# A change to a kernel

A Trainium2 kernel in raw Bass. Each change is traced through the code before it is run; then its result is given, and at the end why.

## The inputs

The reference program's inputs, by name, type and shape:

~~~text
x: float32 [4, 512, 512]
fside_BxSxS_0: float32 [4, 512, 512]
cond_512: float32 [4, 128]
L0_cond_w: float32 [512]
L0_cond_u: float32 [512]
L0_ffn_gate_w: float32 [32, 512]
L0_ffn_bias_corr: float32 [32]
L0_ffn_up_w: float32 [32, 256, 512]
L0_ffn_down_w: float32 [32, 512, 256]
L0_ffn_shared_up_w: float32 [1024, 512]
L0_ffn_shared_down_w: float32 [512, 1024]
~~~

## The kernel

This version passes the check below. Parts that the changes do not touch are left out, as marked.

~~~python
from contextlib import ExitStack
import concourse.bass as bass
from concourse import mybir
from concourse.alu_op_type import AluOpType as ALU
FP = mybir.dt.float32
FR = mybir.dt.float32r
F16 = mybir.dt.float16
I32 = mybir.dt.int32
U32 = mybir.dt.uint32
ACT = mybir.ActivationFunctionType
AX = mybir.AxisListType
B, T, C = 4, 512, 512
NTOK = B * T
TD = 128
E, G, TKG, K, H = 32, 8, 4, 4, 256
EG = E // G
HS = 1024
CAP = 256
SCALE = 2.5
P = 128
NC = C // P
NI = T // P
NJ = HS // P
NH = H // P
NS = CAP // P
SA, SB = CAP // 16, 16
EL = P // SA
NG = E // EL
ROW = C + E
KLIM = 30.0
RAW = 4
def adaln_moe_kernel(nc, xT, kT, xrow, cond, wdec, ubon, gateT, bias, upT, downT, supT, sdownT, out):
    rows = nc.dram_tensor("token_rows", [NTOK, ROW], FP, kind="Internal").ap()
    ctx = ExitStack()
    with ctx:
        def sb(name, shape, dt=FP):
            return ctx.enter_context(nc.sbuf_tensor(name, shape, dt))
        def sem(name):
            return ctx.enter_context(nc.semaphore(name))
        work = sb("work", [P, 16, T])
        kt = [work[:, n, :] for n in (0, 1)]
        er = [work[:, n, :] for n in (2, 3)]
        ek = [work[:, n, :] for n in (4, 5)]
        eu = [work[:, n, :] for n in (6, 7)]
        ekv = [work[:, n, :] for n in (8, 9)]
        dv = [work[:, n, :] for n in (10, 11)]
        nf, nb, df, db = (work[:, n, :] for n in (12, 13, 14, 15))
        raw = work[:, :, :].rearrange("p (s n) t -> p s (n t)", s=RAW)
        pool = sb("flat_or_gathered", [P, RAW * NS * ROW])
        fT = pool[:, 0:2 * NC * T].rearrange("p (b c t) -> p b c t", b=2, c=NC)
        xe = pool[:, :].rearrange("p (s h r) -> p s h r", s=RAW, h=NS)
# ... lines 52 to 54 left out
        UPW = NC * H
        DNW = NH * C
        sup = [sb(f"shared_up{n}", [P, NC, HS], FR) for n in (0, 1)]
        sdn = [sb(f"shared_down{n}", [P, NJ, C], FR) for n in (0, 1)]
        xt = [sb(f"xt{n}", [P, NC, CAP], FR) for n in (0, 1)]
        hr = sb("h_relu", [P, T])
        hq = sb("h_square", [P, 2, T])
        hh = sb("h_hi", [P, 3, T], FR)
        hl = sb("h_lo", [P, 3, T], FR)
        yb = sb("y", [P, 4, C])
        rowb = sb("rows_out", [P, 2, C])
# ... lines 66 to 70 left out
        tf = sb("tf", [P, B])
        tfd = sb("tf_decay", [P, B])
        tfs = sb("tf_scale", [P, B])
        ident = sb("ident", [P, P])
        lower = sb("before", [P, P], F16)
# ... lines 76 to 103 left out
        oa = sb("onehot_a", [P, NI, E, SA], F16)
        ob = sb("onehot_b", [P, NI, E, SB], F16)
        tb1 = eeq[:, :, :].rearrange("p k e -> p (k e)")
        tval = sb("t_val", [P, NS * E])
        tgat = sb("t_gather", [P, NS * E], I32)
        tscat = sb("t_scatter", [P, NS * E], I32)
        tzero = sb("t_zero", [P, NS * E])
        blkbig = sb("t_block", [P, NG, EL, SB])
        dblk = sb("t_diag", [P, NG, SB])
        lsel = sb("t_lhs", [P, NG, 8, SB], F16)
        gi = sb("gather_index", [P, 2, NS], I32)
        si = sb("scatter_index", [P, 2, NS], I32)
        wx = sb("slot_weight", [P, RAW, NS])
        bank = [ctx.enter_context(nc.psum_tensor(f"bank{n}", [P, T], FP)) for n in range(8)]
        acc, ring, misc, idxb = bank[0:4], bank[4:6], bank[6], bank[7]
        ybank, tbank = bank[0:2], bank[6:8]
        s_const, s_gate, s_cond, s_cst = sem("s_const"), sem("s_gate"), sem("s_cond"), sem("s_cst")
        s_tile = [sem("s_tile0"), sem("s_tile1")]
        s_stage = [sem("s_stage0"), sem("s_stage1")]
        s_swh, s_swl = sem("s_shared_hi"), sem("s_shared_lo")
        s_vec = sem("s_vector_chain")
        s_dexp, s_tfe, s_act = sem("s_decay_exp"), sem("s_tf_exp"), sem("s_scalar_chain")
        s_neg, s_dec = sem("s_tf_neg"), sem("s_decay")
        s_clamp, s_ek, s_eu, s_er = sem("s_clamped"), sem("s_ek"), sem("s_eu"), sem("s_er")
        s_ekv, s_du, s_dv = sem("s_ekv"), sem("s_du"), sem("s_dv")
        s_flat, s_fhi, s_flo = sem("s_flat"), sem("s_flat_hi"), sem("s_flat_lo")
        s_full, s_free = sem("s_ring_full"), sem("s_ring_free")
        s_rowe, s_rowd = sem("s_row_copied"), [sem("s_row_stored0"), sem("s_row_stored1")]
        s_lg, s_lgx = sem("s_logits"), sem("s_logits_exp")
# ... lines 133 to 140 left out
        s_raw = [sem(f"s_raw{n}") for n in range(RAW)]
        s_xg = [sem(f"s_gathered{n}") for n in range(RAW)]
        s_uph, s_upl, s_dnh, s_dnl = sem("s_up_hi"), sem("s_up_lo"), sem("s_down_hi"), sem("s_down_lo")
# ... lines 144 to 149 left out
        NT = B * NC
        NROW = NI + NJ
        NCH = 8
        CH = HS
        PER = RAW
        def wait(eng, s, v):
            if not isinstance(v, int) or v > 0:
                eng.wait_ge(s, v)
        def chunk(parts_, q):
            up, dn = parts_
            return up[:, q, :] if q < NC else dn[:, 2 * (q - NC):2 * (q - NC) + 2, :].rearrange("p j c -> p (j c)")
        def staging(q):
            return yb[:, 2 * (q % 2):2 * (q % 2) + 2, :].rearrange("p a c -> p (a c)")
        def turns(eng, step):
            for e in range(-1, PER):
                step(e, e // PER, e % PER)
            with eng.Fori(1, E // PER - 1) as i:
                for u in range(PER):
                    step(i * PER + u, i, u)
            for e in range(E - PER, E + 1):
                step(e, e // PER, e % PER)
        def has(e, d):
            return not isinstance(e, int) or 0 <= e + d < E
        block = ctx.enter_context(nc.Block())
        @block.sync
        def _(sp):
            def load_tile(n):
                b, c = divmod(n, NC)
                if n >= 2:
                    sp.wait_ge(s_dv, n - 1)
                    sp.wait_ge(s_flat, n - 1)
                sp.dma_start(kt[n % 2], kT[c * P:(c + 1) * P, b, :]).then_inc(s_tile[n % 2], 16)
                sp.dma_start(er[n % 2], xT[c * P:(c + 1) * P, b, :]).then_inc(s_tile[n % 2], 16)
            def load_stage(q):
                if q >= 2:
                    sp.wait_ge(s_swl, q - 1)
                src = supT[:, q, :] if q < NC else sdownT[:, 2 * (q - NC):2 * (q - NC) + 2, :].rearrange("p j c -> p (j c)")
                sp.dma_start(staging(q), src).then_inc(s_stage[q % 2], 16)
# ... lines 188 to 192 left out
            sp.dma_start(gate[:, :, :], gateT).then_inc(s_gate, 16)
            sp.dma_start(biasb[:, :], bias.partition_broadcast(P)).then_inc(s_gate, 16)
            for q in range(2):
                load_stage(q)
            q = 2
            for s in range(B + 1):
# ... lines 199 to 207 left out
                    sp.wait_ge(s_zero, 1)
                    sp.dma_start(out[NTOK:NTOK + CAP, :].rearrange("(h p) c -> p h c", h=NS),
                                 hq[:, :, :]).then_inc(s_zst, 16)
                if s == B - 1:
                    sp.wait_ge(s_flat, NT)
                    for e in range(RAW):
                        sp.dma_start(raw[:, e, 0:UPW], upT[e]).then_inc(s_raw[e], 16)
                        sp.dma_start(raw[:, e, UPW:UPW + DNW], downT[e]).then_inc(s_raw[e], 16)
                if s >= 1:
                    for i in range(NI):
                        t = NI * (s - 1) + i
# ... lines 219 to 227 left out
                    t = NI * s - 1
                    sp.wait_ge(s_yx, t + 1)
                    sp.dma_start(out[t * P:(t + 1) * P, :], yb[:, t % 2, :]).then_inc(s_out[t % 2], 16)
            def load_raw(e, u):
                wait(sp, s_upl, e - RAW + 1)
                sp.dma_start(raw[:, u, 0:UPW], upT[e]).then_inc(s_raw[u], 16)
                wait(sp, s_dnl, e - RAW + 1)
                sp.dma_start(raw[:, u, UPW:UPW + DNW], downT[e]).then_inc(s_raw[u], 16)
            with sp.Fori(1, E // RAW) as i:
                for u in range(RAW):
                    sp.wait_ge(s_upl, i * RAW + (u - RAW + 1))
                    sp.dma_start(raw[:, u, 0:UPW], upT[bass.ds(i * RAW + u, 1)].rearrange("o p n -> (o p) n")).then_inc(s_raw[u], 16)
                    sp.wait_ge(s_dnl, i * RAW + (u - RAW + 1))
                    sp.dma_start(raw[:, u, UPW:UPW + DNW], downT[bass.ds(i * RAW + u, 1)].rearrange("o p n -> (o p) n")).then_inc(s_raw[u], 16)
        @block.tensor
        def _(pe):
            def three(dst, lhs, rhs, first, last):
                pe.matmul(dst, lhs[0], rhs[0], start=first, stop=False)
                pe.matmul(dst, lhs[0], rhs[1], start=False, stop=False)
                return pe.matmul(dst, lhs[1], rhs[0], start=False, stop=last)
            def turn_rows(b):
                pe.wait_ge(s_flat, NC * (b + 1))
                if b == 0:
                    pe.wait_ge(s_cst, 1)
                for i in range(NI):
                    m = NROW * b + i
                    wait(pe, s_free, m - 1)
                    for c in range(NC):
                        ins = pe.transpose(ring[m % 2][:, c * P:(c + 1) * P], fT[:, b % 2, c, i * P:(i + 1) * P], ident[:, :])
                    ins.then_inc(s_full, 1)
                if b == 0:
                    pe.wait_ge(s_gate, 32)
# ... lines 260 to 277 left out
            def down(b, j):
                J = NJ * b + j
# ... lines 280 to 308 left out
            def table():
                pe.wait_ge(s_lsel, 1)
                for g in range(NG):
                    ins = pe.matmul(misc[:, 2 * P + g * 2 * EL:2 * P + (g + 1) * 2 * EL],
                                    lsel[:, g, :, :].rearrange("p a b -> p (a b)"), sel[:, :], start=True, stop=True)
                ins.then_inc(s_sel, 1)
            def turn_expert(e, i, u):
                pe.wait_ge(s_xg[u], (i + 1) * 32)
                if isinstance(e, int) and e == 0:
                    pe.wait_ge(s_tab, 1)
                for n in range(2):
                    wait(pe, s_thi, 2 * (e - 1) + n + 1)
                    wait(pe, s_tlo, 2 * (e - 1) + n + 1)
                    for c in (2 * n, 2 * n + 1):
                        for h in range(NS):
                            o = (c % 2) * CAP + h * P
                            ins = pe.transpose(tbank[n][:, o:o + P], xe[:, u, h, c * P:(c + 1) * P], ident[:, :])
                    ins.then_inc(s_tr, 1)
            def expert_weights(u, dn):
                if dn:
                    return [parts[u % 2][:, x, UPW:UPW + DNW].rearrange("p (h c) -> p h c", h=NH) for x in (0, 1)]
                return [parts[u % 2][:, x, 0:UPW].rearrange("p (c h) -> p c h", c=NC) for x in (0, 1)]
            def expert_up(e, u):
                pe.wait_ge(s_tlo, 2 * e + 2)
                pe.wait_ge(s_upl, e + 1)
                pe.wait_ge(s_free, NROW * B + e - 1)
                w = expert_weights(u, False)
                for hb in range(NH):
                    for c in range(NC):
                        ins = three(ring[u % 2][:, hb * CAP:(hb + 1) * CAP], [x[:, c, hb * P:(hb + 1) * P] for x in w],
                                    [x[:, c, :] for x in xt], c == 0, c == NC - 1)
                ins.then_inc(s_full, 1)
            def expert_down(e, u):
                pe.wait_ge(s_ehl, e + 1)
                pe.wait_ge(s_dnl, e + 1)
                w = expert_weights(u, True)
                for h in range(NS):
                    if isinstance(e, int) and e == 0:
                        pe.wait_ge(s_accf, NI * B)
                    wait(pe, s_y, 2 * (e - 1) + h + 1)
                    for hb in range(NH):
                        ins = three(ybank[h][:, :], [x[:, u % 2, hb * CAP + h * P:hb * CAP + (h + 1) * P] for x in (hh, hl)],
                                    [x[:, hb, :] for x in w], hb == 0, hb == NH - 1)
                    ins.then_inc(s_yd, 1)
# ... lines 353 to 369 left out
                        if j == 3:
                            table()
            def step(e, i, u):
                if has(e, 0):
                    expert_up(e, u)
                if has(e, 1):
                    turn_expert(e + 1, i + (u + 1) // PER, (u + 1) % PER)
                if has(e, -1):
                    expert_down(e - 1, (u - 1) % PER)
            turns(pe, step)
        @block.scalar
        def _(act):
            chain = [0]
            def link(ins):
                chain[0] += 1
                ins.then_inc(s_act, 1)
                return chain[0]
            act.wait_ge(s_const, 32)
            act.wait_ge(s_act, link(act.activation(wcol[:, :], wcol[:, :], ACT.Exp)))
            act.activation(wcol[:, :], wcol[:, :], ACT.Exp, scale=-1.0).then_inc(s_dexp, 1)
            act.wait_ge(s_neg, 1)
            act.activation(tf[:, :], tf[:, :], ACT.Exp).then_inc(s_tfe, 1)
            def exps(n):
                act.wait_ge(s_clamp, 2 * n + 1)
                act.activation(ek[n % 2], ek[n % 2], ACT.Exp).then_inc(s_ek, 1)
                act.wait_ge(s_clamp, 2 * n + 2)
                act.activation(eu[n % 2], eu[n % 2], ACT.Exp).then_inc(s_eu, 1)
                act.wait_ge(s_tile[n % 2], 32 * (n // 2 + 1))
                act.wait_ge(s_act, link(act.activation(er[n % 2], er[n % 2], ACT.Exp, scale=-1.0)))
                act.activation(er[n % 2], er[n % 2], ACT.Copy, bias=1.0).then_inc(s_er, 1)
            def flat_high(n):
                b, c = divmod(n, NC)
                act.wait_ge(s_flat, n + 1)
                if b >= 2:
                    act.wait_ge(s_full, NROW * (b - 1))
                act.activation(flat_hi[b % 2][:, c, :], fT[:, b % 2, c, :], ACT.Copy).then_inc(s_fhi, 1)
            def shared_weights_high(q):
                act.wait_ge(s_stage[q % 2], 16 * (q // 2 + 1))
                act.activation(chunk((sup[0], sdn[0]), q), staging(q), ACT.Copy).then_inc(s_swh, 1)
            def post(J):
                b, j = divmod(J, NJ)
                act.wait_ge(s_full, NROW * b + NI + j + 1)
                wait(act, s_sq, J)
                act.activation(hr[:, :], ring[j % 2][:, :], ACT.Relu).then_inc(s_free, 1)
                act.wait_ge(s_free, NROW * b + NI + j + 1)
                wait(act, s_hl, J - 1)
                if J == 0:
                    act.wait_ge(s_zst, 16)
                act.activation(hq[:, J % 2, :], hr[:, :], ACT.Square).then_inc(s_sq, 1)
                act.wait_ge(s_sq, J + 1)
                if J >= 3:
                    last = J - 3
                    if last % NJ == NJ - 1:
                        act.wait_ge(s_acc, NI * (last // NJ + 1))
                    else:
                        act.wait_ge(s_dn, last - last // NJ + 1)
                act.activation(hh[:, J % 3, :], hq[:, J % 2, :], ACT.Copy).then_inc(s_hh, 1)
            def sums_out(b):
                for i in range(NI):
                    t = NI * b + i
                    act.wait_ge(s_acc, t + 1)
                    if t >= 2:
                        act.wait_ge(s_out[t % 2], 16 * (t // 2))
                    else:
                        act.wait_ge(s_swl, NCH)
                    act.activation(yb[:, t % 2, :], acc[i][:, :], ACT.Copy).then_inc(s_accf, 1)
            def rows_out(b):
                for i in range(NI):
                    t = NI * b + i
                    act.wait_ge(s_full, NROW * b + i + 1)
                    if t >= 2:
                        act.wait_ge(s_rowd[t % 2], 16 * (t // 2))
                    elif t == 0:
                        act.wait_ge(s_neg, 1)
                    act.activation(rowb[:, t % 2, :], ring[i % 2][:, :], ACT.Copy).then_inc(s_free, 1)
                    act.wait_ge(s_free, NROW * b + i + 1)
                    act.dma_start(rows[t * P:(t + 1) * P, 0:C], rowb[:, t % 2, :]).then_inc(s_rowd[t % 2], 16)
                act.wait_ge(s_lg, b + 1)
                if b >= 1:
                    act.wait_ge(s_mask, b)
                act.activation(ex[:, :, :].rearrange("p i e -> p (i e)"), misc[:, 0:NI * E], ACT.Exp,
                               scale=-1.0).then_inc(s_lgx, 1)
            def up_high(e, i, u):
                act.wait_ge(s_raw[u], (i + 1) * 32)
                if isinstance(e, int) and e < 2:
                    act.wait_ge(s_full, NROW * (B - 1 + e))
                else:
                    act.wait_ge(s_full, NROW * B + e - 1)
                act.activation(parts[u % 2][:, 0, 0:UPW], raw[:, u, 0:UPW], ACT.Copy).then_inc(s_uph, 1)
            def down_high(e, u):
                if not (isinstance(e, int) and e < 2):
                    act.wait_ge(s_yd, 2 * e - 2)
                act.activation(parts[u % 2][:, 0, UPW:UPW + DNW], raw[:, u, UPW:UPW + DNW], ACT.Copy).then_inc(s_dnh, 1)
            def xt_high(e):
                for n in range(2):
                    act.wait_ge(s_tr, 2 * e + n + 1)
                    if not (isinstance(e, int) and e == 0):
                        act.wait_ge(s_full, NROW * B + e)
                    act.activation(xt[0][:, 2 * n:2 * n + 2, :].rearrange("p c s -> p (c s)"), tbank[n][:, :],
                                   ACT.Copy).then_inc(s_thi, 1)
            def expert_square(e, u):
                act.wait_ge(s_full, NROW * B + e + 1)
                if isinstance(e, int) and e == 0:
                    act.wait_ge(s_sq, NJ * B)
                else:
                    act.wait_ge(s_esq, e)
                act.activation(hr[:, :], ring[u % 2][:, :], ACT.Relu).then_inc(s_free, 1)
                act.wait_ge(s_free, NROW * B + e + 1)
                if isinstance(e, int) and e < 2:
                    act.wait_ge(s_hl, NJ * B)
                else:
                    act.wait_ge(s_ehl, e - 1)
                act.activation(hq[:, u % 2, :], hr[:, :], ACT.Square).then_inc(s_esq, 1)
            def results(e, i, u):
# ... lines 484 to 489 left out
                for h in range(NS):
                    act.wait_ge(s_yd, 2 * e + h + 1)
                    act.activation(yb[:, 2 * (u % 2) + h, :], ybank[h][:, :], ACT.Copy,
                                   scale=wx[:, u, h:h + 1]).then_inc(s_y, 1)
            exps(0)
            for s in range(B + 1):
                for c in range(NC):
# ... lines 497 to 499 left out
                    if s == 0:
                        shared_weights_high(2 * c)
                        shared_weights_high(2 * c + 1)
                    if s >= 1:
                        post(NJ * (s - 1) + 2 * c)
                        post(NJ * (s - 1) + 2 * c + 1)
                    if n < NT:
                        flat_high(n)
                if s >= 1 and s < B:
                    sums_out(s - 1)
                if s < B:
                    rows_out(s)
            def step(e, i, u):
                if has(e, 1):
                    up_high(e + 1, i + (u + 1) // PER, (u + 1) % PER)
                if has(e, 0):
                    down_high(e, u)
                    expert_square(e, u)
                if has(e, 1):
                    xt_high(e + 1)
                if isinstance(e, int) and e == -1:
                    sums_out(B - 1)
                if has(e, -1):
                    results(e - 1, i + (u - 1) // PER, (u - 1) % PER)
            turns(act, step)
        @block.vector
        def _(dve):
            chain = [0]
            def link(ins):
                chain[0] += 1
                ins.then_inc(s_vec, 1)
                return chain[0]
            def tt(o, a, b_, op):
                return link(dve.tensor_tensor(o, a, b_, op))
            def after(n):
                dve.wait_ge(s_vec, n)
            dve.wait_ge(s_cond, 16)
            after(link(dve.tensor_reduce(tf[:, :], rowb[:, 0, :].rearrange("p (b t) -> p b t", b=B), AX.X, ALU.add)))
            dve.tensor_scalar(tf[:, :], tf[:, :], -1.0, 80.0, ALU.mult, ALU.min).then_inc(s_neg, 1)
            def clamp(n):
                dve.wait_ge(s_tile[n % 2], 32 * (n // 2 + 1))
                if n == 0:
                    dve.wait_ge(s_const, 32)
                if n >= 2:
                    dve.wait_ge(s_dv, n - 1)
                dve.tensor_scalar(ek[n % 2], kt[n % 2], KLIM, None, ALU.min).then_inc(s_clamp, 1)
                dve.tensor_scalar(eu[n % 2], kt[n % 2], ucol[:, n % NC:n % NC + 1], KLIM, ALU.add,
                                  ALU.min).then_inc(s_clamp, 1)
            clamp(0)
            dve.wait_ge(s_tfe, 1)
            after(link(dve.tensor_scalar(tf[:, :], tf[:, :], 1.0, None, ALU.add)))
            after(link(dve.reciprocal(tf[:, :], tf[:, :])))
            link(dve.tensor_scalar(tfs[:, :], tf[:, :], 0.2, 0.8, ALU.mult, ALU.add))
            after(link(dve.tensor_scalar(tfd[:, :], tf[:, :], 0.5, 0.5, ALU.mult, ALU.add)))
            dve.wait_ge(s_dexp, 1)
            for b in range(B):
# ... lines 556 to 558 left out
            def wkv(n):
                b, c = divmod(n, NC)
                d = dec[:, b, c:c + 1].to_broadcast([P, T])
                e_, v_ = ek[n % 2], ekv[n % 2]
                after(chain[0])
                dve.wait_ge(s_flat, n) if n else None
                dve.wait_ge(s_ek, n + 1)
                a1 = link(dve.tensor_tensor_scan(df, d, e_, 0.0, ALU.mult, ALU.add))
                a2 = link(dve.tensor_tensor_scan(db[:, ::-1], d, e_[:, ::-1], 0.0, ALU.mult, ALU.add))
                dve.wait_ge(s_ekv, n + 1)
                a3 = link(dve.tensor_tensor_scan(nf, d, v_, 0.0, ALU.mult, ALU.add))
                a4 = link(dve.tensor_tensor_scan(nb[:, ::-1], d, v_[:, ::-1], 0.0, ALU.mult, ALU.add))
                after(a2)
                a5 = tt(df, df, db, ALU.add)
                after(a4)
                a6 = tt(nf, nf, nb, ALU.add)
                dve.wait_ge(s_dv, n + 1)
                after(a5)
                a7 = tt(df, df, eu[n % 2], ALU.add)
                after(a6)
                a8 = tt(nf, nf, dv[n % 2], ALU.add)
                dve.wait_ge(s_er, n + 1)
                after(a7)
                a9 = link(dve.scalar_tensor_tensor(out=df, in0=df, scalar=1e-8, in1=er[n % 2], op0=ALU.max, op1=ALU.mult))
                if n + 1 < NT:
                    clamp(n + 1)
                after(a9)
                a10 = link(dve.reciprocal(df, df))
                if b >= 2:
                    dve.wait_ge(s_flo, NC * (b - 1))
                    dve.wait_ge(s_lg, b - 1)
                after(a10)
                dve.scalar_tensor_tensor(out=fT[:, b % 2, c, :], in0=nf, scalar=tfs[:, b:b + 1], in1=df,
                                         op0=ALU.mult, op1=ALU.mult).then_inc(s_flat, 1)
            def choose(b):
                dve.wait_ge(s_lgx, b + 1)
                if b == 0:
# ... lines 596 to 647 left out
            def place(b):
                dve.wait_ge(s_pos, b + 1)
                if b >= 1:
                    dve.wait_ge(s_idx, b)
                pos = misc[:, P:P + NI * E].rearrange("p (i e) -> p i e", i=NI)
                dve.scalar_tensor_tensor(out=mask[:, :, :], in0=pos, scalar=1.0, in1=mask[:, :, :],
                                         op0=ALU.add, op1=ALU.mult).then_inc(s_pint, 1)
                dve.wait_ge(s_pint, b + 1)
                after(link(dve.tensor_scalar(pint[:, :, :], mask[:, :, :], 1.0, None, ALU.subtract)))
                link(dve.tensor_scalar(pa[:, :, :], pint[:, :, :], 4, None, ALU.arith_shift_right))
                after(link(dve.tensor_scalar(pbt[:, :, :], pint[:, :, :], SB - 1, None, ALU.bitwise_and)))
                for i in range(NI):
                    last = tt(ob[:, i, :, :], pbt[:, i, :][:, :, None].to_broadcast([P, E, SB]),
                              iota[:, 0:SB][:, None, :].to_broadcast([P, E, SB]), ALU.is_equal)
                    tt(oa[:, i, :, :], pa[:, i, :][:, :, None].to_broadcast([P, E, SA]),
                       iota[:, 0:SA][:, None, :].to_broadcast([P, E, SA]), ALU.is_equal)
                    after(last)
                    ins = dve.tensor_scalar(ob[:, i, :, :], ob[:, i, :, :], tid[:, b * NI + i:b * NI + i + 1], None, ALU.mult)
                    if i < NI - 1:
                        link(ins)
                ins.then_inc(s_oh, 1)
            def make_table():
                dve.wait_ge(s_idx, B)
                after(tt(blkbig[:, :, :, :], idxb[:, :].rearrange("p (g e b) -> p g e b", g=NG, e=EL),
                         blk[:, None, :, None].to_broadcast([P, NG, EL, SB]), ALU.mult))
                after(link(dve.tensor_reduce(dblk[:, :, :], blkbig[:, :, :, :].rearrange("p g e b -> p g b e"), AX.X, ALU.add)))
                dve.tensor_tensor(lsel[:, :, :, :], dblk[:, :, None, :].to_broadcast([P, NG, 8, SB]),
                                  low8[:, None, :, None].to_broadcast([P, NG, 8, SB]), ALU.mult).then_inc(s_lsel, 1)
                dve.wait_ge(s_sel, 1)
                after(link(dve.tensor_copy(tval[:, :], misc[:, 2 * P:2 * P + NS * E])))
                after(link(dve.tensor_scalar(tzero[:, :], tval[:, :], 0.0, None, ALU.is_equal)))
                link(dve.tensor_scalar(tgat[:, :], tval[:, :], 1.0, 0.0, ALU.subtract, ALU.max))
                after(tt(tzero[:, :].rearrange("p (e h) -> p e h", h=NS), tzero[:, :].rearrange("p (e h) -> p e h", h=NS),
                         slot[:, None, :].to_broadcast([P, E, NS]), ALU.mult))
                dve.scalar_tensor_tensor(out=tscat[:, :], in0=tval[:, :], scalar=-1.0, in1=tzero[:, :],
                                         op0=ALU.add, op1=ALU.add).then_inc(s_tab, 1)
            wkv(0)
            dve.wait_ge(s_cst, 1)
            for s in range(B):
                for c in range(NC):
# ... lines 688 to 690 left out
                        choose(s - 1)
                if s >= 1:
                    place(s - 1)
            choose(B - 1)
            place(B - 1)
            make_table()
            def up_low(e, u):
                dve.wait_ge(s_uph, e + 1)
                dve.tensor_tensor(parts[u % 2][:, 1, 0:UPW], raw[:, u, 0:UPW],
                                  parts[u % 2][:, 0, 0:UPW].bitcast(FP), ALU.subtract).then_inc(s_upl, 1)
            def down_low(e, u):
                dve.wait_ge(s_dnh, e + 1)
                dve.tensor_tensor(parts[u % 2][:, 1, UPW:UPW + DNW], raw[:, u, UPW:UPW + DNW],
                                  parts[u % 2][:, 0, UPW:UPW + DNW].bitcast(FP), ALU.subtract).then_inc(s_dnl, 1)
            def split_h(e, u):
                dve.wait_ge(s_esq, e + 1)
                if not (isinstance(e, int) and e < 2):
                    dve.wait_ge(s_yd, 2 * e - 2)
                dve.tensor_copy(hh[:, u % 2, :], hq[:, u % 2, :]).then_inc(s_ehh, 1)
                dve.wait_ge(s_ehh, e + 1)
                dve.tensor_tensor(hl[:, u % 2, :], hq[:, u % 2, :], hh[:, u % 2, :].bitcast(FP), ALU.subtract).then_inc(s_ehl, 1)
            def xt_low(e, i, u):
                dve.wait_ge(s_xg[u], (i + 1) * 32)
                if not (isinstance(e, int) and e < RAW):
                    dve.wait_ge(s_y, 2 * (e - RAW + 1))
                dve.tensor_copy(wx[:, u, :][:, :, None], xe[:, u, :, bass.ds(e + C, 1)]).then_inc(s_wx, 1)
                for n in range(2):
                    dve.wait_ge(s_thi, 2 * e + n + 1)
                    dve.tensor_tensor(xt[1][:, 2 * n:2 * n + 2, :].rearrange("p c s -> p (c s)"), tbank[n][:, :],
                                      xt[0][:, 2 * n:2 * n + 2, :].rearrange("p c s -> p (c s)").bitcast(FP),
                                      ALU.subtract).then_inc(s_tlo, 1)
            def step(e, i, u):
                if has(e, 1):
                    up_low(e + 1, (u + 1) % PER)
                if has(e, 0):
                    down_low(e, u)
                    split_h(e, u)
                if has(e, 1):
                    xt_low(e + 1, i + (u + 1) // PER, (u + 1) % PER)
            turns(dve, step)
        @block.gpsimd
        def _(pl):
            def wkv(n):
                pl.wait_ge(s_ek, n + 1)
                pl.tensor_tensor(ekv[n % 2], ek[n % 2], kt[n % 2], ALU.mult).then_inc(s_ekv, 1)
                pl.wait_ge(s_eu, n + 1)
                pl.tensor_tensor(eu[n % 2], eu[n % 2], ek[n % 2], ALU.subtract).then_inc(s_du, 1)
                pl.wait_ge(s_du, n + 1)
                pl.tensor_tensor(dv[n % 2], eu[n % 2], kt[n % 2], ALU.mult).then_inc(s_dv, 1)
            def flat_low(n):
                b, c = divmod(n, NC)
                pl.wait_ge(s_fhi, n + 1)
                pl.tensor_tensor(flat_lo[b % 2][:, c, :], fT[:, b % 2, c, :], flat_hi[b % 2][:, c, :].bitcast(FP),
                                 ALU.subtract).then_inc(s_flo, 1)
            def h_low(J):
                pl.wait_ge(s_hh, J + 1)
                pl.tensor_tensor(hl[:, J % 3, :], hq[:, J % 2, :], hh[:, J % 3, :].bitcast(FP), ALU.subtract).then_inc(s_hl, 1)
            def shared_weights_low(q):
                pl.wait_ge(s_swh, q + 1)
                pl.tensor_tensor(chunk((sup[1], sdn[1]), q), staging(q), chunk((sup[0], sdn[0]), q).bitcast(FP),
                                 ALU.subtract).then_inc(s_swl, 1)
            def add_x(t):
                pl.wait_ge(s_accf, t + 1)
                pl.wait_ge(s_xr[t % 2], 16 * (t // 2 + 1))
                pl.tensor_tensor(yb[:, t % 2, :], yb[:, t % 2, :], yb[:, 2 + t % 2, :], ALU.add).then_inc(s_yx, 1)
            def store_weights(b):
                pl.wait_ge(s_w, b + 1)
                pl.dma_start(rows[b * T:(b + 1) * T, C:C + E].rearrange("(i p) e -> p i e", p=P), wsel[:, :, :]).then_inc(s_wst, 16)
            wkv(0)
            n = [0]
            def seq(ins):
                n[0] += 1
                ins.then_inc(s_ix, 1)
                pl.wait_ge(s_ix, n[0])
# ... lines 765 to 779 left out
                                 pattern=[[-8, 2 * EL]], channel_multiplier=1))
            seq(pl.affine_select(out=sel[:, :], in_=sel[:, :], compare_op=ALU.is_gt, fill=0.0, base=8,
                                 pattern=[[8, 2 * EL]], channel_multiplier=-1))
            seq(pl.memset(tval[:, 0:8], 0.0))
            seq(pl.memset(low8[:, :], 0.0))
            for m in range(P // 8):
                seq(pl.affine_select(out=low8[:, :], in_=low8[:, :], compare_op=ALU.not_equal, fill=1.0, base=-8 * m,
                                     pattern=[[-1, 8]], channel_multiplier=1))
            pl.memset(hq[:, :, :], 0.0).then_inc(s_zero, 1)
            pl.memset(tzero[:, :], 0.0).then_inc(s_cst, 1)
            base = n[0]
            for s in range(B + 1):
                for c in range(NC):
# ... lines 793 to 795 left out
                    if s == 0:
                        shared_weights_low(2 * c)
                        shared_weights_low(2 * c + 1)
                    if 1 <= s < B:
                        h_low(NJ * (s - 1) + 2 * c)
                        h_low(NJ * (s - 1) + 2 * c + 1)
                    if m < NT:
                        flat_low(m)
                    if 1 <= s < B and c == 2:
                        store_weights(s - 1)
                if 1 <= s < B:
                    for i in range(NI):
                        add_x(NI * (s - 1) + i)
            def copy_index(dst, src, at, count):
                pl.tensor_copy(dst, src[:, bass.ds(at, NS)]).then_inc(s_ix, 1)
                pl.wait_ge(s_ix, count)
            def gather(e, i, u, count):
                if not (isinstance(e, int) and e < RAW):
                    pl.wait_ge(s_tr, 2 * (e - RAW) + 2)
                    pl.wait_ge(s_wx, e - RAW + 1)
                if not (isinstance(e, int) and e < 2):
                    pl.wait_ge(s_xg[(u - 2) % RAW], (i + (u - 2) // RAW + 1) * 32)
                copy_index(gi[:, u % 2, :], tgat, e * NS, count)
                pl.sem_inc(s_go, 1)
# ... lines 820 to 822 left out
            def add_result(e, i, u, count):
                if not (isinstance(e, int) and e < 1):
                    pl.wait_ge(s_sc[(u - 1) % 2], (2 * (i + (u - 1) // PER) + ((u - 1) % PER) // 2 + 1) * 32)
                copy_index(si[:, u % 2, :], tscat, e * NS, count)
                pl.wait_ge(s_y, 2 * e + 2)
# ... lines 828 to 846 left out
            def step(e, i, u):
                if isinstance(e, int):
                    done = base + 2 + max(0, min(e, E - 3) + 1) + max(0, e - 1)
                else:
                    done = e * 2 + (base + 2)
                if has(e, 3):
                    gather(e + 3, i + (u + 3) // PER, (u + 3) % PER, done + 1)
                    done = done + 1
                if has(e, -1):
                    add_result(e - 1, i + (u - 1) // PER, (u - 1) % PER, done + 1)
# ... lines 857 to 859 left out
def kernel(**inputs):
# ... lines 861 to 882 left out
    for name, value in arrays.items():
        given[name] = np.ascontiguousarray(value)
        args.append(nc.dram_tensor(name, given[name].shape, FP, kind="ExternalInput").ap())
    out = nc.dram_tensor("out_rows", [NTOK + CAP, C], FP, kind="ExternalOutput").ap()
# ... lines 887 to 890 left out
~~~

## The check

Each version is built for the chip and then run in the instruction-level simulator with its race detector on. The run must end, and the outputs must be finite and agree with the reference within bounds. A version can fail by a data race, a semaphore race, a deadlock, NaN or inf, wrong values, a read of memory that it has not written, or a refusal by the build. The simulator fills memory that was never written with NaN and refuses most reads of bytes that still belong to an earlier tile.

## Change 1, to the kernel above

~~~diff
--- before.py
+++ after.py
@@ -37,15 +37,17 @@
             return ctx.enter_context(nc.sbuf_tensor(name, shape, dt))
         def sem(name):
             return ctx.enter_context(nc.semaphore(name))
-        work = sb("work", [P, 16, T])
+        work = sb("work", [P, 18, T])
         kt = [work[:, n, :] for n in (0, 1)]
         er = [work[:, n, :] for n in (2, 3)]
         ek = [work[:, n, :] for n in (4, 5)]
         eu = [work[:, n, :] for n in (6, 7)]
         ekv = [work[:, n, :] for n in (8, 9)]
         dv = [work[:, n, :] for n in (10, 11)]
-        nf, nb, df, db = (work[:, n, :] for n in (12, 13, 14, 15))
-        raw = work[:, :, :].rearrange("p (s n) t -> p s (n t)", s=RAW)
+        num = [work[:, n, :] for n in (12, 13)]
+        den = [work[:, n, :] for n in (14, 15)]
+        nb, db = work[:, 16, :], work[:, 17, :]
+        raw = work[:, 0:16, :].rearrange("p (s n) t -> p s (n t)", s=RAW)
         pool = sb("flat_or_gathered", [P, RAW * NS * ROW])
         fT = pool[:, 0:2 * NC * T].rearrange("p (b c t) -> p b c t", b=2, c=NC)
         xe = pool[:, :].rearrange("p (s h r) -> p s h r", s=RAW, h=NS)
@@ -56,7 +58,8 @@
         DNW = NH * C
         sup = [sb(f"shared_up{n}", [P, NC, HS], FR) for n in (0, 1)]
         sdn = [sb(f"shared_down{n}", [P, NJ, C], FR) for n in (0, 1)]
-        xt = [sb(f"xt{n}", [P, NC, CAP], FR) for n in (0, 1)]
+        xt_even = [sb(f"xt{n}", [P, NC, CAP], FR) for n in (0, 1)]
+        xt = [xt_even, [x[:, 0, :].rearrange("p (c s) -> p c s", c=NC) for x in sup]]
         hr = sb("h_relu", [P, T])
         hq = sb("h_square", [P, 2, T])
         hh = sb("h_hi", [P, 3, T], FR)
@@ -108,7 +111,7 @@
         tgat = sb("t_gather", [P, NS * E], I32)
         tscat = sb("t_scatter", [P, NS * E], I32)
         tzero = sb("t_zero", [P, NS * E])
-        blkbig = sb("t_block", [P, NG, EL, SB])
+        blkbig = nb.rearrange("p (g e b) -> p g e b", g=NG, e=EL)
         dblk = sb("t_diag", [P, NG, SB])
         lsel = sb("t_lhs", [P, NG, 8, SB], F16)
         gi = sb("gather_index", [P, 2, NS], I32)
@@ -126,6 +129,7 @@
         s_neg, s_dec = sem("s_tf_neg"), sem("s_decay")
         s_clamp, s_ek, s_eu, s_er = sem("s_clamped"), sem("s_ek"), sem("s_eu"), sem("s_er")
         s_ekv, s_du, s_dv = sem("s_ekv"), sem("s_du"), sem("s_dv")
+        s_den, s_rcp = sem("s_den"), sem("s_reciprocal")
         s_flat, s_fhi, s_flo = sem("s_flat"), sem("s_flat_hi"), sem("s_flat_lo")
         s_full, s_free = sem("s_ring_full"), sem("s_ring_free")
         s_rowe, s_rowd = sem("s_row_copied"), [sem("s_row_stored0"), sem("s_row_stored1")]
@@ -208,11 +212,6 @@
                     sp.wait_ge(s_zero, 1)
                     sp.dma_start(out[NTOK:NTOK + CAP, :].rearrange("(h p) c -> p h c", h=NS),
                                  hq[:, :, :]).then_inc(s_zst, 16)
-                if s == B - 1:
-                    sp.wait_ge(s_flat, NT)
-                    for e in range(RAW):
-                        sp.dma_start(raw[:, e, 0:UPW], upT[e]).then_inc(s_raw[e], 16)
-                        sp.dma_start(raw[:, e, UPW:UPW + DNW], downT[e]).then_inc(s_raw[e], 16)
                 if s >= 1:
                     for i in range(NI):
                         t = NI * (s - 1) + i
@@ -228,11 +227,11 @@
                     t = NI * s - 1
                     sp.wait_ge(s_yx, t + 1)
                     sp.dma_start(out[t * P:(t + 1) * P, :], yb[:, t % 2, :]).then_inc(s_out[t % 2], 16)
-            def load_raw(e, u):
-                wait(sp, s_upl, e - RAW + 1)
-                sp.dma_start(raw[:, u, 0:UPW], upT[e]).then_inc(s_raw[u], 16)
-                wait(sp, s_dnl, e - RAW + 1)
-                sp.dma_start(raw[:, u, UPW:UPW + DNW], downT[e]).then_inc(s_raw[u], 16)
+                if s == B - 1:
+                    sp.wait_ge(s_flat, NT)
+                    for e in range(RAW):
+                        sp.dma_start(raw[:, e, 0:UPW], upT[e]).then_inc(s_raw[e], 16)
+                        sp.dma_start(raw[:, e, UPW:UPW + DNW], downT[e]).then_inc(s_raw[e], 16)
             with sp.Fori(1, E // RAW) as i:
                 for u in range(RAW):
                     sp.wait_ge(s_upl, i * RAW + (u - RAW + 1))
@@ -336,7 +335,7 @@
                 for hb in range(NH):
                     for c in range(NC):
                         ins = three(ring[u % 2][:, hb * CAP:(hb + 1) * CAP], [x[:, c, hb * P:(hb + 1) * P] for x in w],
-                                    [x[:, c, :] for x in xt], c == 0, c == NC - 1)
+                                    [x[:, c, :] for x in xt[u % 2]], c == 0, c == NC - 1)
                 ins.then_inc(s_full, 1)
             def expert_down(e, u):
                 pe.wait_ge(s_ehl, e + 1)
@@ -370,10 +369,10 @@
                         if j == 3:
                             table()
             def step(e, i, u):
+                if has(e, 1):
+                    turn_expert(e + 1, i + (u + 1) // PER, (u + 1) % PER)
                 if has(e, 0):
                     expert_up(e, u)
-                if has(e, 1):
-                    turn_expert(e + 1, i + (u + 1) // PER, (u + 1) % PER)
                 if has(e, -1):
                     expert_down(e - 1, (u - 1) % PER)
             turns(pe, step)
@@ -397,6 +396,10 @@
                 act.wait_ge(s_tile[n % 2], 32 * (n // 2 + 1))
                 act.wait_ge(s_act, link(act.activation(er[n % 2], er[n % 2], ACT.Exp, scale=-1.0)))
                 act.activation(er[n % 2], er[n % 2], ACT.Copy, bias=1.0).then_inc(s_er, 1)
+            def reciprocal(n):
+                act.wait_ge(s_den, n + 1)
+                act.wait_ge(s_act, link(act.activation(er[n % 2], den[n % 2], ACT.Ln)))
+                act.activation(er[n % 2], er[n % 2], ACT.Exp, scale=-1.0).then_inc(s_rcp, 1)
             def flat_high(n):
                 b, c = divmod(n, NC)
                 act.wait_ge(s_flat, n + 1)
@@ -460,12 +463,12 @@
                 if not (isinstance(e, int) and e < 2):
                     act.wait_ge(s_yd, 2 * e - 2)
                 act.activation(parts[u % 2][:, 0, UPW:UPW + DNW], raw[:, u, UPW:UPW + DNW], ACT.Copy).then_inc(s_dnh, 1)
-            def xt_high(e):
+            def xt_high(e, u):
                 for n in range(2):
                     act.wait_ge(s_tr, 2 * e + n + 1)
                     if not (isinstance(e, int) and e == 0):
-                        act.wait_ge(s_full, NROW * B + e)
-                    act.activation(xt[0][:, 2 * n:2 * n + 2, :].rearrange("p c s -> p (c s)"), tbank[n][:, :],
+                        act.wait_ge(s_full, NROW * B + e - 1)
+                    act.activation(xt[u % 2][0][:, 2 * n:2 * n + 2, :].rearrange("p c s -> p (c s)"), tbank[n][:, :],
                                    ACT.Copy).then_inc(s_thi, 1)
             def expert_square(e, u):
                 act.wait_ge(s_full, NROW * B + e + 1)
@@ -500,23 +503,29 @@
                     if s == 0:
                         shared_weights_high(2 * c)
                         shared_weights_high(2 * c + 1)
+                    if s >= 1 and c == 0:
+                        flat_high(n - 1)
+                        rows_out(s - 1)
                     if s >= 1:
                         post(NJ * (s - 1) + 2 * c)
+                        if n < NT:
+                            reciprocal(n)
                         post(NJ * (s - 1) + 2 * c + 1)
-                    if n < NT:
-                        flat_high(n)
+                    elif n < NT:
+                        reciprocal(n)
+                    if c >= 1 and n < NT:
+                        flat_high(n - 1)
                 if s >= 1 and s < B:
                     sums_out(s - 1)
-                if s < B:
-                    rows_out(s)
             def step(e, i, u):
                 if has(e, 1):
                     up_high(e + 1, i + (u + 1) // PER, (u + 1) % PER)
                 if has(e, 0):
                     down_high(e, u)
+                if has(e, 1):
+                    xt_high(e + 1, (u + 1) % PER)
+                if has(e, 0):
                     expert_square(e, u)
-                if has(e, 1):
-                    xt_high(e + 1)
                 if isinstance(e, int) and e == -1:
                     sums_out(B - 1)
                 if has(e, -1):
@@ -549,7 +558,7 @@
             dve.wait_ge(s_tfe, 1)
             after(link(dve.tensor_scalar(tf[:, :], tf[:, :], 1.0, None, ALU.add)))
             after(link(dve.reciprocal(tf[:, :], tf[:, :])))
-            link(dve.tensor_scalar(tfs[:, :], tf[:, :], 0.2, 0.8, ALU.mult, ALU.add))
+            link(dve.tensor_scalar(tfs[:, :], tf[:, :], -0.2, -0.8, ALU.mult, ALU.add))
             after(link(dve.tensor_scalar(tfd[:, :], tf[:, :], 0.5, 0.5, ALU.mult, ALU.add)))
             dve.wait_ge(s_dexp, 1)
             for b in range(B):
@@ -559,9 +568,11 @@
             def wkv(n):
                 b, c = divmod(n, NC)
                 d = dec[:, b, c:c + 1].to_broadcast([P, T])
-                e_, v_ = ek[n % 2], ekv[n % 2]
-                after(chain[0])
-                dve.wait_ge(s_flat, n) if n else None
+                e_, v_, nf, df = ek[n % 2], ekv[n % 2], num[n % 2], den[n % 2]
+                if n + 1 < NT:
+                    clamp(n + 1)
+                if n >= 2:
+                    dve.wait_ge(s_flat, n - 1)
                 dve.wait_ge(s_ek, n + 1)
                 a1 = link(dve.tensor_tensor_scan(df, d, e_, 0.0, ALU.mult, ALU.add))
                 a2 = link(dve.tensor_tensor_scan(db[:, ::-1], d, e_[:, ::-1], 0.0, ALU.mult, ALU.add))
@@ -579,17 +590,22 @@
                 a8 = tt(nf, nf, dv[n % 2], ALU.add)
                 dve.wait_ge(s_er, n + 1)
                 after(a7)
-                a9 = link(dve.scalar_tensor_tensor(out=df, in0=df, scalar=1e-8, in1=er[n % 2], op0=ALU.max, op1=ALU.mult))
-                if n + 1 < NT:
-                    clamp(n + 1)
-                after(a9)
-                a10 = link(dve.reciprocal(df, df))
+                dve.scalar_tensor_tensor(out=df, in0=df, scalar=1e-8, in1=er[n % 2], op0=ALU.max, op1=ALU.mult).then_inc(s_den, 1)
+                if n >= 1:
+                    divide(n - 1)
+                return a8
+            def divide(n):
+                b, c = divmod(n, NC)
+                dve.wait_ge(s_rcp, n + 1)
+                a1 = tt(den[n % 2], den[n % 2], er[n % 2], ALU.mult)
+                a2 = link(dve.scalar_tensor_tensor(out=num[n % 2], in0=num[n % 2], scalar=tfs[:, b:b + 1], in1=er[n % 2],
+                                                   op0=ALU.mult, op1=ALU.mult))
                 if b >= 2:
                     dve.wait_ge(s_flo, NC * (b - 1))
                     dve.wait_ge(s_lg, b - 1)
-                after(a10)
-                dve.scalar_tensor_tensor(out=fT[:, b % 2, c, :], in0=nf, scalar=tfs[:, b:b + 1], in1=df,
-                                         op0=ALU.mult, op1=ALU.mult).then_inc(s_flat, 1)
+                after(a2)
+                dve.scalar_tensor_tensor(out=fT[:, b % 2, c, :], in0=den[n % 2], scalar=2.0, in1=num[n % 2],
+                                         op0=ALU.subtract, op1=ALU.mult).then_inc(s_flat, 1)
             def choose(b):
                 dve.wait_ge(s_lgx, b + 1)
                 if b == 0:
@@ -691,6 +707,7 @@
                         choose(s - 1)
                 if s >= 1:
                     place(s - 1)
+            divide(NT - 1)
             choose(B - 1)
             place(B - 1)
             make_table()
@@ -716,17 +733,18 @@
                 dve.tensor_copy(wx[:, u, :][:, :, None], xe[:, u, :, bass.ds(e + C, 1)]).then_inc(s_wx, 1)
                 for n in range(2):
                     dve.wait_ge(s_thi, 2 * e + n + 1)
-                    dve.tensor_tensor(xt[1][:, 2 * n:2 * n + 2, :].rearrange("p c s -> p (c s)"), tbank[n][:, :],
-                                      xt[0][:, 2 * n:2 * n + 2, :].rearrange("p c s -> p (c s)").bitcast(FP),
+                    dve.tensor_tensor(xt[u % 2][1][:, 2 * n:2 * n + 2, :].rearrange("p c s -> p (c s)"), tbank[n][:, :],
+                                      xt[u % 2][0][:, 2 * n:2 * n + 2, :].rearrange("p c s -> p (c s)").bitcast(FP),
                                       ALU.subtract).then_inc(s_tlo, 1)
             def step(e, i, u):
                 if has(e, 1):
                     up_low(e + 1, (u + 1) % PER)
                 if has(e, 0):
                     down_low(e, u)
-                    split_h(e, u)
                 if has(e, 1):
                     xt_low(e + 1, i + (u + 1) // PER, (u + 1) % PER)
+                if has(e, 0):
+                    split_h(e, u)
             turns(dve, step)
         @block.gpsimd
         def _(pl):
@@ -796,11 +814,13 @@
                     if s == 0:
                         shared_weights_low(2 * c)
                         shared_weights_low(2 * c + 1)
+                    if s >= 1 and c == 0:
+                        flat_low(m - 1)
                     if 1 <= s < B:
                         h_low(NJ * (s - 1) + 2 * c)
                         h_low(NJ * (s - 1) + 2 * c + 1)
-                    if m < NT:
-                        flat_low(m)
+                    if c >= 1 and m < NT:
+                        flat_low(m - 1)
                     if 1 <= s < B and c == 2:
                         store_weights(s - 1)
                 if 1 <= s < B:
~~~

### Trace

1. The diff, in order.
 - `work` grows from 16 to 18 rows. `num` and `den` get two slots each (rows 12-15), `nb`/`db` move to rows 16/17, and `raw` stays on rows 0-15.
 - `xt` becomes a pair of sets: the old buffers, and row 0 of `sup[0]`/`sup[1]`.
 - `blkbig` becomes a view of `nb`.
 - New semaphores `s_den` and `s_rcp`.
 - sync: the first `raw` loads move later within trip s = B-1, and the unused `load_raw` goes.
 - PE: `xt[u % 2]`; `turn_expert(e+1)` goes before `expert_up(e)`.
 - ACT: new `reciprocal(n)` (Ln, then Exp into `er`); `xt_high` takes `u` and waits one `s_full` count less; `flat_high` lags by one tile; `rows_out` moves; `expert_square` comes after `xt_high`.
 - DVE: `tfs` is negated; in `wkv`, `clamp(n+1)` moves to the top, the `after(chain[0])` goes and the wait on `s_flat` becomes n-1; new `divide`; `xt_low` precedes `split_h`.
 - Pool: `flat_low` lags by one.

2. Shapes. `sup` row 0 holds HS = 1024 elements, and NC*CAP = 4*256 = 1024. `blkbig` needs NG*EL*SB = 4*8*16 = 512 = T. Both views fit. `work` grows by 4 KiB per partition and `blkbig` gives back 2 KiB. The total cannot be formed from the printed lines, and this growth is small.

3. Arithmetic. ACT leaves r ≈ 1/den in `er`. `divide` forms den*r, then num*tfs*r with tfs negative, then (den*r - 2) times that, which is num*r*scale*(2 - den*r). This is one Newton step with the right sign. The Trainium skill gives Exp a table with error up to 165 ULP, and the step refines that.

4. Does Ln overwrite `er` too early? The product that reads it carries `.then_inc(s_den, 1)`, and `reciprocal` begins with `act.wait_ge(s_den, n + 1)`. Ln to Exp is ordered by the `s_act` link. `divide` waits on `s_rcp`. Closed.

5. DVE scratch across tiles: `wkv(n+1)` overwrites `db` and `nb`. Their readers a5 and a6 in `wkv(n)` are waited for by `after(a5)` and `after(a6)` before a7 and a8's successors are issued: `after(a5)` precedes a7 and `after(a6)` precedes a8. Closed. `num` and `den` slot n%2 are rewritten by `wkv(n)` after `dve.wait_ge(s_flat, n - 1)`, which is met by `divide(n-2)`. Closed. The dropped `after(chain[0])` may also have covered the writes of `dec`; those lines are left out, so nothing rests on them.

6. Who supplies what `clamp(n+1)` needs, now at the top of `wkv(n)`? `clamp(m)` begins with `dve.wait_ge(s_tile[m % 2], 32 * (m // 2 + 1))`. `load_tile(m)` for m >= 2 begins with `sp.wait_ge(s_dv, m - 1)` and `sp.wait_ge(s_flat, m - 1)`, and only then issues the two DMAs of 16 each.
 `s_flat` is now incremented at the end of `divide` only. `divide(j)` is called from `wkv(j+1)`, after its scans, by `if n >= 1: divide(n - 1)`; the other call is `divide(NT - 1)` near the end.

7. First trip, n = 0. `clamp(0)` ran on tile 0. `wkv(0)` calls `clamp(1)`: tile 1 has m < 2, so its load has no wait on `s_flat`; `s_tile[1]` reaches 32 and the wait passes. The scans run and `s_den` becomes 1. No `divide` is called, so `s_flat` is still 0. ACT can run `reciprocal(0)` and raise `s_rcp` to 1.

8. Second trip, n = 1. The first thing `wkv(1)` issues is `clamp(2)`, which waits for `s_tile[0] >= 32 * (2 // 2 + 1) = 64`. Tile 0 gave 32. The other 32 come from `load_tile(2)`, which waits for `s_flat >= 1`. That increment is the last instruction of `divide(0)`, which stands at the end of the same `wkv(1)`, behind the wait on `s_tile[0]`. The DVE queue is strict FIFO by the Trainium skill, so `divide(0)` cannot be issued past its own engine's wait.

9. Can anything else break the cycle? Could a left-out line call `divide` sooner, or raise `s_flat`? `divide` is a name this change adds, and left-out lines outside the hunks are unchanged, so they cannot call it. As for `s_flat`, `turn_rows` waits for NC*(b+1) and the sync engine for NT, one count per tile, which leaves no room for other increments. `s_tile[0]` likewise gets 32 per tile: `clamp`, `exps` and the loads all count it so. `load_tile` itself is unchanged and printed with its wait. The cycle stands: DVE waits for tile 2, sync waits for `s_flat` 1, and that waits for DVE.

10. The old order had no such cycle: `clamp(n+1)` came late in `wkv(n)` and needed `s_flat >= n`, which `wkv(n-1)` had already raised to n in its final instruction. Deferring that instruction by one tile moved the increment behind the clamp that needs it. A middle trip has the same form: `wkv(5)` calls `clamp(6)`, `load_tile(6)` wants `s_flat` 5, and only `divide(4)`, at the end of `wkv(5)`, gives it. The run never gets that far.

11. The remaining places, briefly. `xt_high(e, u)` writes a slot last read by `expert_up(e-2)`; `s_full >= NROW*B + e - 1` covers that, and for e = 1 it covers the last shared fill that read `sup`. On PE, `turn_expert(e+1)` waits for `s_thi`/`s_tlo` of expert e, which ACT and DVE produce one step earlier, before `expert_square` and `split_h` of e-1. Closed. The first `raw` loads still wait for `s_flat` NT, so every tile buffer is finished with.

12. Weighing: the cycle at `clamp(2)` in the second tile does not depend on the schedule, and stands ahead of every later phase. A race in the first tile is conceivable only through the left-out `dec` lines. Nothing printed shows one, and the changed `er`, `den` and `num` accesses close by `s_den`, `s_rcp` and `s_flat`. The forecast is that DVE, the sync queue and then all the other engines stop, with `s_flat` at 0.

Verdict before the run: it deadlocks (chance of passing: 2 in 100).

### Result

The version deadlocked.

~~~text
DeadlockException: Deadlock detected!
simulate(): machine quiescent with 29 timeline(s) still parked — deadlock:
  core 0 I-2145: parked on SemWait { wait: SyncWait { sync_type: semaphore, id: 116, ant_name: Some("s_clamped"), wait_mode: sem_ge_imm, wait_value: Some(5), wait_reg: None }, receive_overhead_ns: 8 }
  core 0 I-261: parked on SemWait { wait: SyncWait { sync_type: semaphore, id: 125, ant_name: Some("s_flat"), wait_mode: sem_ge_imm, wait_value: Some(4), wait_reg: None }, receive_overhead_ns: 12 }
  core 0 I-3208: parked on SemWait { wait: SyncWait { sync_type: semaphore, id: 104, ant_name: Some("s_tile0"), wait_mode: sem_ge_imm, wait_value: Some(64), wait_reg: None }, receive_overhead_ns: 11 }
[cut]
~~~

## Trying a fix

Step 8 found it: `s_tile0` at 64 is `clamp(2)` awaiting `load_tile(2)`. `s_clamped` at 5 is `exps(2)`; `s_flat` at 4 is likely `turn_rows(0)`. `clamp(n + 1)` must follow `divide(n - 1)`; the load's wait must stay because `divide` reads `er`. The message is cut.

~~~diff
--- before.py
+++ after.py
@@ -570,6 +570,4 @@
                 d = dec[:, b, c:c + 1].to_broadcast([P, T])
                 e_, v_, nf, df = ek[n % 2], ekv[n % 2], num[n % 2], den[n % 2]
-                if n + 1 < NT:
-                    clamp(n + 1)
                 if n >= 2:
                     dve.wait_ge(s_flat, n - 1)
@@ -594,4 +592,6 @@
                 if n >= 1:
                     divide(n - 1)
+                if n + 1 < NT:
+                    clamp(n + 1)
                 return a8
             def divide(n):
~~~

`divide(n - 1)` raises `s_flat` to n, exactly what `load_tile(n + 1)` needs before `clamp(n + 1)`. `divide(n - 1)` needs only `reciprocal(n - 1)`, which likely precedes `exps(n + 1)` on ACT. Counts, buffers and space are unchanged. The risks are left-out orders of `exps`, `choose` and the PE work, and a later fault in the expert phase that the early stop hid. The printed waits there close, so passing is likely. Chance of passing: 85 in 100.

The patched version passed the check.

The pass confirms the cycle and the cure; the patched version was not run on a chip. It gives up issuing `clamp(n + 1)` ahead of the scans of `wkv(n)`. The forecast's "needs only `reciprocal(n - 1)`" is false from the third batch on: `divide` also waits for `s_flo` and `s_lg`. The places of `exps`, `choose` and the PE work are in left-out lines and were guessed. `load_tile` still holds `kt` behind `s_flat`, which only `er` needs, so the try's "must follow" holds only while both loads share that wait or `s_tile`.

## Why change 1 failed

The vector queue is strict FIFO, by the Trainium skill's PSUM page, so an increment queued behind a wait cannot satisfy it, even through another engine. Before the change `clamp(n + 1)` needed `s_flat` at n, which the last instruction of `wkv(n - 1)` had already raised.

On a chip. A chip would hang too (not run).

The trace in hindsight. The forecast was right. Steps 6 to 8 and step 10 decided it and hold.

The Newton sign that step 3 derives is correct.

The `s_flat` at 0 of step 12 fits the code, but the printed text shows only that it is below 4. Step 5 left the removed `after(chain[0])` open because the `dec` lines are left out. The deadlock does not settle that, but the patched version does not restore the wait and met no race in the simulator.

To carry over. When a software pipeline delays the instruction that frees a buffer and advances the wait on its refill, run the first trips by hand and check that the freeing increment is not queued behind that wait on the same in-order engine. Put the wait after the increment, or give the data that share one load gate their own waits and semaphores, or add a slot.
